# A change to a kernel

A Trainium2 kernel in raw Bass. Each change is traced through the code before it is run; then its result is given, and at the end why.

## The inputs

From the reference program:

~~~python
kernel_name = 'mk_decoder_preln_d2_seqx_r8_1ef056'
~~~

The reference program's inputs, by name, type and shape:

~~~text
x: float32 [4, 256, 128]
ctx_1024: float32 [4, 256, 128]
mask_BxS2_bk0: bool [4, 256]
L0_attn_in_proj_w: float32 [128, 772]
L0_attn_conv_w: float32 [512, 1, 4]
L0_attn_conv_b: float32 [512]
L0_attn_dt_bias: float32 [4]
L0_attn_A_log: float32 [4]
L0_attn_D: float32 [4]
L0_attn_norm_w: float32 [256]
L0_attn_out_proj_w: float32 [256, 128]
L0_xattn_ln_x_w: float32 [128]
L0_xattn_ln_x_b: float32 [128]
L0_xattn_ln_l_w: float32 [128]
L0_xattn_ln_l_b: float32 [128]
L0_xattn_Wq: float32 [128, 512]
L0_xattn_Wkv: float32 [128, 1024]
L0_xattn_q_scale: float32 [64]
L0_xattn_k_scale: float32 [64]
L0_xattn_Wo: float32 [512, 128]
L0_xattn_ln_o_w: float32 [128]
L0_xattn_ln_o_b: float32 [128]
L0_ffn_wf: float32 [128, 128]
L0_ffn_uf: float32 [128, 128]
L0_ffn_bf: float32 [128]
L0_ffn_wi: float32 [128, 128]
L0_ffn_ui: float32 [128, 128]
L0_ffn_bi: float32 [128]
L0_ffn_wc: float32 [128, 128]
L0_ffn_uc: float32 [128, 128]
L0_ffn_bc: float32 [128]
L0_ffn_wo: float32 [128, 128]
L0_ffn_uo: float32 [128, 128]
L0_ffn_bo: float32 [128]
L0_ffn_in_c: float32 [128]
L1_attn_qw: float16 [128, 128]
L1_attn_kw: float16 [128, 128]
L1_attn_vw: float16 [128, 128]
L1_attn_ow: float16 [128, 128]
L1_xattn_wq: float32 [128, 128]
L1_xattn_wk: float32 [128, 128]
L1_xattn_wv: float32 [128, 128]
L1_xattn_wo: float32 [128, 128]
L1_ffn_gate_w: float32 [16, 128]
L1_ffn_ws_in: float32 [128, 128]
L1_ffn_vs_in: float32 [128, 128]
L1_ffn_ws_out: float32 [128, 128]
L1_ffn_e_win: float32 [16, 128, 64]
L1_ffn_e_vin: float32 [16, 128, 64]
L1_ffn_e_wout: float32 [16, 64, 128]
~~~

## The kernel

This version passes the check below. Parts that the changes do not touch are left out, as marked.

~~~python
from contextlib import ExitStack
import concourse.bass as bass
from concourse import mybir
F32 = mybir.dt.float32
F16 = mybir.dt.float16
BF16 = mybir.dt.bfloat16
U8 = mybir.dt.uint8
U32 = mybir.dt.uint32
I32 = mybir.dt.int32
ALU = mybir.AluOpType
ACT = mybir.ActivationFunctionType
AX = mybir.AxisListType
P = 128
B = 4
S = 256
D = 128
NT = B * S // P
# ... lines 18 to 21 left out
XH = 8
XD = 64
XC = 4
AH = 16
AD = 8
TOPC = 5
E = 16
TOPE = 4
HC = 9
PADE = E + 4
SPEC_M = [("in_w", 772), ("conv_w", 16), ("conv_b", 4), ("dt_bias", 4), ("a_log", 4), ("skip", 2), ("norm_w", 2), ("out_w", 256)]
SPEC_X = [("lnx_w", 1), ("lnx_b", 1), ("lnl_w", 1), ("lnl_b", 1), ("q_scale", 1), ("k_scale", 1), ("wq", 512), ("wkv", 1024), ("wo", 512),
          ("lno_w", 128), ("lno_b", 128), ("q_scale_row", 64), ("k_scale_row", 64)]
SPEC_F = [("wf", 128), ("uf", 128), ("wi", 128), ("ui", 128), ("wc", 128), ("uc", 128), ("wo", 128), ("uo", 128),
          ("bf", 1), ("bi", 1), ("bc", 1), ("bo", 1), ("in_c", 1)]
SPEC_A = [("qw", 128), ("kw", 128), ("vw", 128), ("ow", 128)]
SPEC_C = [("wq", 128), ("wk", 128), ("wv", 128), ("wo", 128)]
SPEC_E = [("gate", 16), ("ws_in", 128), ("vs_in", 128), ("e_win", 1024), ("e_vin", 1024), ("w_out", 1152)]
SPEC_K = [("ident", 128), ("ones", 128), ("tri", 128), ("gmask", 384), ("dft", 768), ("idft", 512), ("keep", 1), ("sixteen", 1),
          ("jmod", 8), ("bd", 128), ("permute", 128)]
SPEC_R = [("cos", 256), ("sin", 256)]
SPEC_H = [("ident", 128), ("selq1", 512), ("selq2", 512), ("selk1", 512), ("selk2", 512)]
SPEC_B = [("ident", 128), ("mask_row", 128), ("mask_col", 128), ("expand", 1024)]
# ... lines 45 to 47 left out
    at, out = 0, {}
# ... lines 49 to 55 left out
        self.number = {}
    def add(self, key):
        assert key not in self.number, key
        self.number[key] = len(self.number)
        return self.number[key]
def decoder(nc, io, stages=6):
    ctx = ExitStack()
    with ctx:
# ... lines 64 to 68 left out
        for_act, for_vec = Uses(0), Uses(4)
        def pbank(uses, key, n=512):
            b = uses.first + uses.number[key] % 4
            return ps[:, b * 512:b * 512 + n]
        w_m, w_x, w_f = sb("w_m", [P, width(SPEC_M)]), sb("w_x", [P, width(SPEC_X)]), sb("w_f", [P, width(SPEC_F)])
        w_k = sb("w_k", [P, width(SPEC_K)])
        M, X0, F, K = columns(w_m, SPEC_M), columns(w_x, SPEC_X), columns(w_f, SPEC_F), columns(w_k, SPEC_K)
        ident = K["ident"]
# ... lines 77 to 79 left out
        uT = [sb(f"uT{i}", [P, B, S]) for i in range(2)]
# ... lines 81 to 88 left out
        XTOP = 13664
        WA = 24128
        WB = 12800
        regA, regB = sb("regA", [P, WA]), sb("regB", [P, WB])
        class Carve:
            def __init__(self, region, size, at=0):
                self.region, self.size, self.at = region, size, at
            def f32(self, n):
                a = self.region[:, self.at:self.at + n]
                self.at += n
                assert self.at <= self.size, (self.at, self.size)
                return a
            def f16(self, n):
                return self.f32(n // 2).bitcast(F16)
            def bf16(self, n):
                return self.f32(n // 2).bitcast(BF16)
# ... lines 105 to 149 left out
        A1, C1, R, KH, KB = columns(w_a, SPEC_A), columns(w_c, SPEC_C), columns(w_r, SPEC_R), columns(w_h, SPEC_H), columns(w_b, SPEC_B)
        above = a.at
# ... lines 152 to 167 left out
        mneg = a.f16(2 * 2 * 4 * 128).rearrange("p (v q j c) -> p v q j c", v=2, q=2, j=4)
        oc1 = a.f32(2 * 256).rearrange("p (v n) -> p v n", v=2)
        or1 = a.f32(2 * 256).rearrange("p (v q n) -> p v q n", v=2, q=2)
        rec1 = a.f32(B * 32).rearrange("p (b q h) -> p b q h", b=B, q=2)
# ... lines 172 to 178 stand in the diff
        top = a.f32(B * 8).rearrange("p (b n) -> p b n", b=B)
        topi = a.f32(B * 8).rearrange("p (b n) -> p b n", b=B).bitcast(U32)
        topf = a.f32(B * 8).rearrange("p (b n) -> p b n", b=B)
        tope = a.f32(B * 8).rearrange("p (b n) -> p b n", b=B)
        ntop = a.f32(B)
        tsum = a.f32(B)
        trec = a.f32(B)
        delta = a.f32(B * 8).rearrange("p (b n) -> p b n", b=B)
        deli = a.f32(B * 8).rearrange("p (b n) -> p b n", b=B).bitcast(U32)
        delm = a.f32(B * 8).rearrange("p (b n) -> p b n", b=B).bitcast(U32)
        delf = a.f32(B * 8).rearrange("p (b n) -> p b n", b=B)
        hit = a.f32(B * 5 * 8).rearrange("p (b k j) -> p b k j", b=B, k=5)
        hitw = a.f32(B * 5 * 8).rearrange("p (b k j) -> p b k j", b=B, k=5)
        roll = a.f32(B * 8).rearrange("p (b j) -> p b j", b=B)
        mbd = a.f32(B * 128).rearrange("p (b h j) -> p b h j", b=B, h=16)
        place = a.f32(B * 512).rearrange("p (b t h r) -> p b t h r", b=B, t=2, h=2)
        a = Carve(regA, XTOP)
        hid = a.f32(HC * 1024).rearrange("p (c t) -> p c t", c=HC)
        sil = a.f32(2 * 512).rearrange("p (v n) -> p v n", v=2)
        hmul = a.f32(2 * 512).rearrange("p (v n) -> p v n", v=2)
        gex = a.f32(NT * E).rearrange("p (t e) -> p t e", t=NT)
        gde = a.f32(NT * E).rearrange("p (t e) -> p t e", t=NT)
        gpad = a.f32(NT * PADE).rearrange("p (t e) -> p t e", t=NT)
        grep = a.f32(NT * PADE).rearrange("p (t e) -> p t e", t=NT)
        gtop = a.f32(NT * 8).rearrange("p (t e) -> p t e", t=NT)
        gfind = a.f32(NT * 8).rearrange("p (t e) -> p t e", t=NT)
        gsum = a.f32(NT)
        grec = a.f32(NT)
        comb = a.f32(NT * E).rearrange("p (t e) -> p t e", t=NT)
        comr = a.f32(2 * NT * E).rearrange("p (v t e) -> p v t e", v=2, t=NT)
        comb3 = a.bf16(NT * 48).rearrange("p (t s e) -> p t s e", t=NT, s=3)
        combT = a.bf16(1024)
        bb = Carve(regB, WB)
        w_e = bb.f32(width(SPEC_E))
        G = columns(w_e, SPEC_E)
        va1 = bb.f32(NT * AH * 32).rearrange("p (t h n) -> p t h n", t=NT, h=AH)
        kr = bb.f32(2 * 512).rearrange("p (h b n) -> p h b n", h=2, b=B)
        vr = bb.f32(2 * 512).rearrange("p (h b n) -> p h b n", h=2, b=B)
        vo = bb.f32(1024).rearrange("p (b n) -> p b n", b=B)
        pr = bb.f32(3 * 512).rearrange("p (f n) -> p f n", f=3)
        names = ["x_in", "m_in", "k_in", "c_in", "xw_in", "f_in", "a_in", "h_in", "r_in", "b_in", "c1_in", "e_in", "mask_in", "stored"]
        x_in, m_in, k_in, c_in, xw_in, f_in, a_in, h_in, r_in, b_in, c1_in, e_in, mask_in, stored = [sem(n) for n in names]
        act_full, act_free, vec_full, vec_free = sem("act_full"), sem("act_free"), sem("vec_full"), sem("vec_free")
# ... lines 222 to 270 left out
        for step, s, tile in ORDER:
# ... lines 272 to 274 left out
        for n in range(4 * B + 4):
            b, i = n // 4, n % 4
            if b + 1 < B:
                AORDER.append(("row", b + 1, i))
# ... lines 279 to 283 left out
                AORDER.append(("back", (n - 2) // 4, (n - 2) % 4))
            if b + 1 < B and i == 3:
                AORDER.append(("stack", b + 1, 0))
            if n >= 4 and i == 2:
# ... lines 288 to 295 stand in the diff
        den_ready, decay_ready, msq_ready, rms_ready = sem("den_ready"), sem("decay_ready"), sem("msq_ready"), sem("rms_ready")
        sq_ready, ssq_ready, rnk_ready = sem("sq_ready"), sem("ssq_ready"), sem("rnk_ready")
        val_ones, vac_mask, shift_ready = sem("val_ones"), sem("vac_mask"), sem("shift_ready")
# ... lines 299 to 301 left out
        place_zero, prod_ready, mbd_ready, corr_diff, corr_exp = sem("place_zero"), sem("prod_ready"), sem("mbd_ready"), sem("corr_diff"), sem("corr_exp")
        gpad_set, comb_ready = sem("gpad_set"), sem("comb_ready")
        res_ready, rest_ready = sem("res_ready"), sem("rest_ready")
        @block.tensor
        def _(pe):
            def act_bank(key):
                n = for_act.add(key)
                if n >= 4:
                    pe.wait_ge(act_free, n - 3)
                return pbank(for_act, key)
            def vec_bank(key):
                n = for_vec.add(key)
                if n >= 4:
                    pe.wait_ge(vec_free, n - 3)
                return pbank(for_vec, key)
            def act_has(key):
                pe.wait_ge(act_free, for_act.number[key] + 1)
            def vec_has(key):
                pe.wait_ge(vec_free, for_vec.number[key] + 1)
            def rows_turn(k, b):
                pe.wait_ge(ln_rows, 4 * k + b + 1)
                t = act_bank(("uT", k, b))
                for hf in range(2):
                    last = pe.transpose(t[:, hf * P:(hf + 1) * P], urow[ROW[k]][:, 2 * b + hf, :], ident)
                last.then_inc(act_full, 1)
            def values(s, tile):
                if s == 0:
                    act_has(("uT", 1, tile // 2))
                else:
                    vec_has(("uT", 2, tile // 2))
# ... lines 332 to 334 left out
            def head_rows(s, tile):
                u = UNIT[s, tile]
                if s == 0:
                    act_has(("uT", 1, tile // 2))
                else:
                    vec_has(("uT", 2, tile // 2))
                t = vec_bank(("kr", u))
                w = X0["wq"] if s == 2 else X0["wkv"][:, 0:512]
                pe.matmul(t, (uT[0] if s else cnT)[:, tile // 2, tile % 2 * P:(tile % 2 + 1) * P], w, start=True, stop=True).then_inc(vec_full, 1)
            def head_turn(s, tile):
# ... lines 345 to 349 left out
                last.then_inc(act_full, 1)
                if s == 2:
                    t = act_bank(("qT", u)).bitcast(F16)
                    for c in range(XC):
                        last = pe.transpose(t[:, c * P:(c + 1) * P], parts[:, u % 2, 1024 + c * P:1024 + (c + 1) * P], ident16)
                    last.then_inc(act_full, 1)
            def corr_rows(name, b):
                t = act_bank(("cr", name, b))
                for hf in range(2):
# ... lines 359 to 370 stand in the diff
            pe.wait_ge(m_in, 16)
            act_has(("uT", 0, B - 1))
            t = vec_bank("dt")
            for tile in range(NT):
                last = pe.matmul(t[:, tile * MH:(tile + 1) * MH], uT[0][:, tile // 2, tile % 2 * P:(tile % 2 + 1) * P],
                                 M["in_w"][:, 768:772], start=True, stop=True)
            last.then_inc(vec_full, 1)
            for kind, b, c in ORDER:
                h = c
                if kind == "in":
                    t = vec_bank(("in", b, c)) if c >= 2 else act_bank(("in", b, c))
                    pe.matmul(t, M["in_w"][:, c * P:(c + 1) * P], uT[0][:, 2 * b:2 * b + 2, :], start=True, stop=True)\
                      .then_inc(vec_full if c >= 2 else act_full, 1)
                elif kind == "cum":
# ... lines 385 to 388 left out
                    pe.matmul(t[:, :, 1, :], K["ones"], da[:, 0::2, :], start=False, stop=True).then_inc(vec_full, 1)
# ... lines 390 to 406 left out
                elif kind == "front":
                    pe.wait_ge(conv_ready, 4 * (b // 2) + 2)
                    t = vec_bank(("xrow", b))
                    for hf in range(2):
                        for c in range(2):
                            at = b * S + hf * P
# ... lines 413 to 452 left out
                elif kind == "sim":
# ... lines 454 to 457 left out
                    at = b % 2 * S
# ... lines 459 to 464 left out
                elif kind == "pv":
# ... lines 466 to 472 left out
                    at = h % 2 * 64
# ... lines 474 to 477 left out
                    last.then_inc(vec_full, 1)
                elif kind == "result":
# ... lines 480 to 485 left out
                    last.then_inc(vec_full, 1)
                elif kind == "corr_rows":
                    if b == "k" and h == 0:
                        pe.wait_ge(c1_in, 16)
                    corr_rows(b, h)
                elif kind == "corr_vo":
                    act_has(("cr", "v", B - 1))
                    for bp in range(2):
                        t = act_bank(("vo", bp))
                        for i in range(2):
                            for hf in range(2):
                                at = (2 * i + hf) * P
                                last = pe.matmul(t[:, at:at + P], vr[:, hf, 2 * bp + i, :], C1["wo"], start=True, stop=True)
# ... lines 499 to 505 stand in the diff
                    for hf in range(2):
                        last = pe.transpose(t[:, hf * P:(hf + 1) * P], urow[ROW[3]][:, 2 * b + hf, :], ident)
                    last.then_inc(vec_full, 1)
                elif kind == "gates":
                    if b == 0:
                        pe.wait_ge(f_in, 16)
                    vec_has(("uT", 3, b))
                    fi, g = act_bank(("fi", b)), act_bank(("g", b))
# ... lines 514 to 519 left out
                    last.then_inc(act_full, 2)
# ... lines 521 to 563 left out
            for kind, b, i in AORDER:
# ... lines 565 to 612 left out
                elif kind == "pv":
# ... lines 614 to 621 left out
                    last.then_inc(act_full, 1)
                elif kind == "back":
# ... lines 624 to 627 left out
                    last.then_inc(vec_full, 1)
                elif kind == "turn":
                    vec_has(("aback", b, 3))
                    t = act_bank(("oT1", b))
                    for qt in range(2):
                        last = pe.transpose(t[:, qt * P:(qt + 1) * P], or1[:, b % 2, qt, :], ident)
                    last.then_inc(act_full, 1)
                else:
                    act_has(("oT1", b))
                    t = vec_bank(("out4", b))
                    for qt in range(2):
                        last = pe.matmul(t[:, qt * P:(qt + 1) * P], oT1[:, b % 2, qt * P:(qt + 1) * P], wa32[:, 384:512], start=True, stop=True)
# ... lines 640 to 711 stand in the diff
            steps = 0
            def after(ins):
                nonlocal steps
                steps += 1
                ins.then_inc(act_step, 1)
                act.wait_ge(act_step, steps)
            def full(key):
                act.wait_ge(act_full, for_act.number[key] + 1)
            def vec_bank_full(key):
                act.wait_ge(vec_full, for_vec.number[key] + 1)
            def vec_bank_read(key):
                act.wait_ge(vec_free, for_vec.number[key] + 1)
            def copy_out(key, dst, src, scale=1.0):
                full(key)
                act.activation(dst, src, ACT.Copy, scale=scale).then_inc(act_free, 1)
            def copy_uT(k, b):
                copy_out(("uT", k, b), uT[ROW[k]][:, b, :], pbank(for_act, ("uT", k, b), S))
            def values(s, tile):
# ... lines 730 to 732 left out
                act.activation(dst, pbank(for_act, key).rearrange("p (c s d) -> p c s d", c=XC, s=2), ACT.Copy,
                               scale=maskf[:, tile:tile + 1] if s == 0 else 1.0).then_inc(act_free, 1)
# ... lines 735 to 740 left out
            def head_lead(s, tile):
# ... lines 742 to 748 left out
                if s == 2:
                    rows = sqr[:, u % 2, :].rearrange("p (h d) -> p h d", h=XH).unsqueeze(2).broadcast_to([P, XH, 2, XD])
                    dst = parts[:, u % 2, 0:1024].rearrange("p (h s d) -> p h s d", h=XH, s=2)
                else:
                    rows = sqr[:, u % 2, :].rearrange("p (c s d) -> p c s d", c=XC, s=2)
                    dst = parts[:, u % 2, 0:1024].rearrange("p (c s d) -> p c s d", c=XC, s=4)[:, :, 0::3, :]
                act.activation(dst, rows, ACT.Copy).then_inc(lead_parts, 1)
            def head_turned(s, tile):
                u = UNIT[s, tile]
                at = (tile % 4 if s else tile) * P
# ... lines 759 to 761 left out
            def corr_rows(name, b):
                copy_out(("cr", name, b), {"q": qr, "k": kr, "v": vr}[name][:, :, b, :],
                         pbank(for_act, ("cr", name, b), 256).rearrange("p (h n) -> p h n", h=2))
# ... lines 765 to 858 left out
            for p in range(2):
# ... lines 860 to 863 left out
                for k in range(2):
                    act.wait_ge(rope_ready, 2 * p + k + 1)
                    act.activation(qh[:, k, 0, p * 512:(p + 1) * 512], rot[:, k, 0, :], ACT.Copy).then_inc(lead_ready, 1)
# ... lines 867 to 869 left out
            for kind, b, i in AORDER:
# ... lines 871 to 875 left out
                elif kind == "col":
                    for part in range(3):
                        key = ("col", b, i, part)
                        full(key)
                        act.activation(pT1[:, n % 3, part * 512:(part + 1) * 512], pbank(for_act, key), ACT.Exp, scale=1.0 / 11.3125)\
                           .then_inc(act_free, 1)
                elif kind == "pv":
                    if n >= 2:
                        vec_bank_full(("aback", (n - 2) // 4, (n - 2) % 4))
                    copy_out(("apv", b, i), oc1[:, n % 2, :], pbank(for_act, ("apv", b, i), 256))
                elif kind == "turn":
                    if b >= 2:
                        vec_bank_full(("out4", b - 2))
# ... lines 889 to 915 stand in the diff
                        vec_bank_read(used[-2])
                    act.activation(sil[:, len(used) % 2, :], pbank(for_act, key), ACT.Silu).then_inc(act_free, 1)
                    used.append(("cw" if c < 8 else "vin", p, c))
        @block.vector
        def _(vec):
            steps = 0
            def after(ins):
                nonlocal steps
                steps += 1
                ins.then_inc(vec_step, 1)
                vec.wait_ge(vec_step, steps)
            def full(key):
                vec.wait_ge(vec_full, for_vec.number[key] + 1)
            def own(key):
                vec.wait_ge(vec_free, for_vec.number[key] + 1)
            def act_read(key):
                vec.wait_ge(act_free, for_act.number[key] + 1)
            def var(k, b, src):
                vec.bn_stats(stats[:, k, 2 * b, :], src[:, 2 * b, :])
                after(vec.bn_stats(stats[:, k, 2 * b + 1, :], src[:, 2 * b + 1, :]))
                vec.bn_aggr(mv[:, k, 2 * b, :], stats[:, k, 2 * b, :])
                vec.bn_aggr(mv[:, k, 2 * b + 1, :], stats[:, k, 2 * b + 1, :]).then_inc(ln_var, 1)
            def rows(k, b, src):
                vec.wait_ge(ln_rstd, 4 * k + b + 1)
                for t in (2 * b, 2 * b + 1):
                    last = vec.tensor_scalar(urow[ROW[k]][:, t, :], src[:, t, :], mv[:, k, t, 0:1], rstd[:, k, t:t + 1],
                                             ALU.subtract, ALU.mult)
                last.then_inc(ln_rows, 1)
            def residual(key, b):
                full(key)
                xb = x[:, 2 * b:2 * b + 2, :]
                vec.tensor_tensor(xb, xb, pbank(for_vec, key, 256).rearrange("p (t n) -> p t n", t=2), ALU.add).then_inc(vec_free, 1)
                own(key)
# ... lines 949 to 980 left out
                vec.tensor_tensor(row, pbank(for_vec, ("kr", u)).rearrange("p (h d) -> p h d", h=XH),
                                  rnk[:, s, tile, :].unsqueeze(2).broadcast_to([P, XH, XD]), ALU.mult).then_inc(vec_free, 1)
# ... lines 983 to 1037 left out
                    vec.tensor_tensor(gm, pbank(for_vec, ("G", b), 384), K["gmask"], ALU.mult).then_inc(vec_free, 1)
# ... lines 1039 to 1163 left out
            for kind, b, i in AORDER:
                n = 4 * b + i
                if kind == "row":
                    for part in range(3):
# ... lines 1168 to 1170 left out
                        vec.tensor_reduce(dst, pbank(for_vec, key).rearrange("p (j k) -> p j k", j=heads), AX.X, ALU.max).then_inc(vec_free, 1)
                    if i == 3:
                        own(key)
                        if b >= 2:
                            vec.wait_ge(act_full, for_act.number[("st2", b - 2, 1)] + 1)
# ... lines 1176 to 1179 left out
                elif kind == "back":
                    key = ("aback", b, i)
                    full(key)
                    t = pbank(for_vec, key, 256).rearrange("p (q j n) -> p q j n", q=2, j=4)
                    d = rec1[:, b, :, 4 * i:4 * i + 4].unsqueeze(3)
                    after(vec.reciprocal(d, t[:, :, :, AD:AD + 1]))
                    o = or1[:, b % 2, :, :].rearrange("p q (j i d) -> p q j i d", j=4, i=4)[:, :, :, i, :]
                    vec.tensor_tensor(o, t[:, :, :, 0:AD], d.broadcast_to([P, 2, 4, AD]), ALU.mult).then_inc(vec_free, 1)
                elif kind == "out":
                    residual(("out4", b), b)
                    var(5, b, x)
# ... lines 1191 to 1265 stand in the diff
                    act_read(("hin", p, c))
                    if c == 8:
                        vec.tensor_tensor(o, sil[:, n % 2, :], pbank(for_vec, ("vin", p, c)), ALU.mult).then_inc(vec_free, 1)
                    else:
                        vec.tensor_tensor(hmul[:, n % 2, :], sil[:, n % 2, :], pbank(for_vec, ("vin", p, c)), ALU.mult).then_inc(vec_free, 1)
                        full(("cw", p, c))
# ... lines 1272 to 1278 stand in the diff
        def _(pool):
            steps = 0
            def after(ins):
                nonlocal steps
                steps += 1
                ins.then_inc(pool_step, 1)
                pool.wait_ge(pool_step, steps)
            def root(dst, tmp, src, n, eps, done):
                after(pool.tensor_scalar(tmp, src, eps, None, ALU.add))
                pool.tensor_tensor(dst, tmp, half[:, 0:n], ALU.pow).then_inc(done, 1)
            def norm_root(k, b):
                pool.wait_ge(ln_var, 4 * k + b + 1)
                root(rstd[:, k, 2 * b:2 * b + 2], rtmp[:, k, 2 * b:2 * b + 2], mv[:, k, 2 * b:2 * b + 2, 1], 2, EPS, ln_rstd)
# ... lines 1292 to 1326 left out
            for b in range(B):
                norm_root(4, b)
            for n in range(4):
                pool.wait_ge(lead_ready, n + 1)
                p, k = n // 2, n % 2
                pool.tensor_tensor(qh[:, k, 1, p * 512:(p + 1) * 512], rot[:, k, 0, :], qh[:, k, 0, p * 512:(p + 1) * 512], ALU.subtract)\
                    .then_inc(rest_ready, 1)
            after(pool.memset(mneg, 0.0))
            pool.sem_inc(mneg_zero, 1)
            pool.memset(va1[:, :, :, 2 * AD:32], 0.0)
# ... lines 1337 to 1350 stand in the diff
                                   (mask8, "mask", mask_in), (w_f, "f", f_in)):
                sp.dma_start(dst[:], io[src]).then_inc(done, 16)
            sp.wait_ge(ln_var, 4 * 2 + B)
            for dst, src, done in ((w_c, "c", c1_in), (w_a, "a", a_in), (w_r, "r", r_in), (w_h, "h", h_in), (w_b, "b", b_in)):
                sp.dma_start(dst, io[src]).then_inc(done, 16)
            if stages >= 6:
                sp.wait_ge(vec_full, for_vec.number[("out1", B - 1)] + 1)
                sp.dma_start(w_e, io["e"]).then_inc(e_in, 16)
            for b in range(B):
                sp.wait_ge(res_ready, b + 1 if stages >= 6 else 4)
                sp.dma_start(io["out"][:, 2 * b:2 * b + 2, :], x[:, 2 * b:2 * b + 2, :]).then_inc(stored, 16)
            sp.wait_ge(stored, 16 * B)
def program(nc, arrays, stages=6):
# ... lines 1364 to 1371 left out
def kernel(**inputs):
# ... lines 1373 to 1377 left out
    def pack(spec, parts):
        cols = []
# ... lines 1380 to 1383 left out
        return np.ascontiguousarray(np.concatenate(cols, axis=1))
# ... lines 1385 to 1402 left out
    corr = pack(SPEC_C, {n: w["L1_xattn_" + n] for n, _ in SPEC_C})
# ... lines 1404 to 1417 left out
    dft = np.stack([cos, sin_mid, cos_mid], axis=1).reshape(2, P, 3, P).transpose(1, 0, 2, 3)
# ... lines 1419 to 1453 left out
~~~

## The check

Each version is built for the chip and then run in the instruction-level simulator with its race detector on. The run must end, and the outputs must be finite and agree with the reference within bounds. A version can fail by a data race, a semaphore race, a deadlock, NaN or inf, wrong values, a read of memory that it has not written, or a refusal by the build. The simulator fills memory that was never written with NaN and refuses most reads of bytes that still belong to an earlier tile.

## Change 1, to the kernel above

~~~diff
--- before.py
+++ after.py
@@ -172,7 +172,7 @@
         a = Carve(regA, WA, above)
         oT1 = a.f32(2 * 256).rearrange("p (v n) -> p v n", v=2)
         pT1 = a.f32(3 * 1536).rearrange("p (v n) -> p v n", v=3)
-        a = Carve(regA, XTOP)
+        a = Carve(regA, WA, above)
         qr = a.f32(2 * 512).rearrange("p (h b n) -> p h b n", h=2, b=B)
         sab = a.f32(2 * 512).rearrange("p (f n) -> p f n", f=2)
         prod = a.f32(2 * 512).rearrange("p (f n) -> p f n", f=2)
@@ -288,8 +288,13 @@
                 AORDER.append(("turn", b - 1, 0))
             if n >= 4 and i == 3:
                 AORDER.append(("out", b - 1, 0))
-        EORDER = [("up", 0, 8), ("turn", 0, 0)] + [("up", 0, c) for c in range(8)] + [("up", 1, c) for c in (8, 0, 1, 2)]
-        EORDER += [("down", 0, 0), ("down", 0, 1)] + [("up", 1, c) for c in range(3, 8)] + [("down", 1, 2), ("down", 1, 3)]
+        EORDER = [(step, p, 0) for step, p in (
+            ("rows5", 0), ("turn5", 0), ("rows5", 1), ("queries", 0), ("turn5", 1), ("spectra", 0), ("queries", 1), ("delays", 0),
+            ("spectra", 1), ("weights", 0), ("delays", 1), ("mix", 0), ("weights", 1), ("out5", 0), ("mix", 1), ("rows6", 0), ("out5", 1),
+            ("turn6", 0), ("rows6", 1))]
+        EORDER += [("up", 0, 8), ("choice", 0, 0), ("turn6", 1, 0)] + [("up", 0, c) for c in range(4)] + [("choice", 1, 0)]
+        EORDER += [("up", 0, c) for c in range(4, 8)] + [("up", 1, c) for c in (8, 0, 1)] + [("down", 0, 0), ("down", 0, 1)]
+        EORDER += [("up", 1, c) for c in range(2, 8)] + [("down", 1, 2), ("down", 1, 3)]
         da_ready, conv_ready, w_ready, gated, ysq_ready = sem("da_ready"), sem("conv_ready"), sem("w_ready"), sem("gated"), sem("ysq_ready")
         tap_ready, lead_parts, parts_ready, q_scaled, ident16_set = sem("tap_ready"), sem("lead_parts"), sem("parts_ready"), sem("q_scaled"), sem("ident16_set")
         dt_abs, dt_log, ea_ready = sem("dt_abs"), sem("dt_log"), sem("ea_ready")
@@ -359,12 +364,12 @@
                     src = (uT[1] if name == "q" else cT)[:, b, hf * P:(hf + 1) * P]
                     last = pe.matmul(t[:, hf * P:(hf + 1) * P], src, C1["w" + name], start=True, stop=True)
                 last.then_inc(act_full, 1)
-            def spectrum(name, f):
-                t = act_bank(("fk", f)) if name == "k" else vec_bank(("fq", f))
+            def spectrum(f):
+                t = act_bank(("fk", f))
                 for hf in range(2):
                     at = hf * 384 + f * P
-                    last = pe.matmul(t, K["dft"][:, at:at + P], (kr if name == "k" else qr)[:, hf, :, :], start=(hf == 0), stop=(hf == 1))
-                last.then_inc(act_full if name == "k" else vec_full, 1)
+                    last = pe.matmul(t, K["dft"][:, at:at + P], kr[:, hf, :, :], start=(hf == 0), stop=(hf == 1))
+                last.then_inc(act_full, 1)
             pe.wait_ge(k_in, 16)
             for b in range(B):
                 rows_turn(0, b)
@@ -499,7 +504,7 @@
                         last.then_inc(act_full, 1)
                 elif kind == "corr_spectra":
                     for f in range(3):
-                        spectrum("k", f)
+                        spectrum(f)
                 elif kind == "turn3":
                     pe.wait_ge(ln_rows, 4 * 3 + b + 1)
                     t = vec_bank(("uT", 3, b))
@@ -640,72 +645,82 @@
                     last.then_inc(vec_full, 1)
             if stages < 5:
                 return
-            for b in range(B):
-                rows_turn(5, b)
-            for b in range(B):
-                act_has(("uT", 5, b))
-                corr_rows("q", b)
-            act_has(("cr", "q", B - 1))
-            for f in range(2):
-                spectrum("q", f)
-            for bp in range(2):
-                t = vec_bank(("corr", bp))
-                pe.wait_ge(prod_ready, 1)
-                for b in range(2):
-                    at = (2 * bp + b) * P
-                    pe.matmul(t[:, b * S:(b + 1) * S], prod[:, 0, at:at + P], K["idft"][:, 0:S], start=True, stop=False)
-                    last = pe.matmul(t[:, b * S:(b + 1) * S], prod[:, 1, at:at + P], K["idft"][:, S:2 * S], start=False, stop=True)
-                last.then_inc(vec_full, 1)
-            pe.wait_ge(mbd_ready, 1)
-            t = act_bank("mix")
-            for b in range(B):
-                last = pe.matmul(t[:, b * P:(b + 1) * P], mbd[:, b, :, :].rearrange("p h j -> p (h j)"), K["permute"], start=True, stop=True)
-            last.then_inc(act_full, 1)
-            act_has("mix")
-            for b in range(B):
-                t = vec_bank(("out5", b))
-                for tile in range(2):
-                    for hf in range(2):
-                        last = pe.matmul(t[:, tile * P:(tile + 1) * P], place[:, b, tile, hf, :], vo[:, b, hf * P:(hf + 1) * P],
-                                         start=(hf == 0), stop=(hf == 1))
-                last.then_inc(vec_full, 1)
-            if stages < 6:
-                return
-            pe.wait_ge(e_in, 16)
-            for b in range(B):
-                rows_turn(6, b)
-            act_has(("uT", 6, B - 1))
-            t = act_bank("gl")
-            for tile in range(NT):
-                last = pe.matmul(t[:, tile * E:(tile + 1) * E], uT[0][:, tile // 2, tile % 2 * P:(tile % 2 + 1) * P], G["gate"], start=True, stop=True)
-            last.then_inc(act_full, 1)
             for kind, p, c in EORDER:
-                if kind == "turn":
-                    pe.wait_ge(comb_ready, 1)
-                    t = vec_bank("cbT").bitcast(BF16)
-                    for tile in range(NT):
-                        last = pe.transpose(t[0:48, tile * P:(tile + 1) * P], comb3[:, tile, :, :].rearrange("p s e -> p (s e)"), KB["ident"])
+                pair = (2 * p, 2 * p + 1)
+                if kind in ("turn5", "turn6"):
+                    for b in pair:
+                        rows_turn(int(kind[-1]), b)
+                elif kind == "queries":
+                    for b in pair:
+                        act_has(("uT", 5, b))
+                        corr_rows("q", b)
+                elif kind == "spectra":
+                    act_has(("cr", "q", pair[1]))
+                    t = vec_bank(("fq", p))
+                    for f in range(2):
+                        for hf in range(2):
+                            at = hf * 384 + f * P
+                            last = pe.matmul(t[:, f * S:(f + 1) * S], K["dft"][:, at:at + P], qr[:, hf, 2 * p:2 * p + 2, :],
+                                             start=(hf == 0), stop=(hf == 1))
                     last.then_inc(vec_full, 1)
+                elif kind == "delays":
+                    t = vec_bank(("corr", p))
+                    pe.wait_ge(prod_ready, p + 1)
+                    for b in range(2):
+                        at = (2 * p + b) * P
+                        pe.matmul(t[:, b * S:(b + 1) * S], prod[:, 0, at:at + P], K["idft"][:, 0:S], start=True, stop=False)
+                        last = pe.matmul(t[:, b * S:(b + 1) * S], prod[:, 1, at:at + P], K["idft"][:, S:2 * S], start=False, stop=True)
+                    last.then_inc(vec_full, 1)
+                elif kind == "mix":
+                    pe.wait_ge(mbd_ready, p + 1)
+                    t = act_bank(("mix", p))
+                    for b in pair:
+                        last = pe.matmul(t[:, b % 2 * P:(b % 2 + 1) * P], mbd[:, b, :, :].rearrange("p h j -> p (h j)"), K["permute"],
+                                         start=True, stop=True)
+                    last.then_inc(act_full, 1)
+                elif kind == "out5":
+                    act_has(("mix", p))
+                    for b in pair:
+                        t = vec_bank(("out5", b))
+                        for tile in range(2):
+                            for hf in range(2):
+                                last = pe.matmul(t[:, tile * P:(tile + 1) * P], place[:, b, tile, hf, :], vo[:, b, hf * P:(hf + 1) * P],
+                                                 start=(hf == 0), stop=(hf == 1))
+                        last.then_inc(vec_full, 1)
                 elif kind == "up":
+                    if c == 8:
+                        if p == 0:
+                            pe.wait_ge(e_in, 16)
+                        act_has(("uT", 6, pair[1]))
+                        t = act_bank(("gl", p))
+                        for tile in range(4):
+                            last = pe.matmul(t[:, tile * E:(tile + 1) * E], uT[0][:, 2 * p + tile // 2, tile % 2 * P:(tile % 2 + 1) * P],
+                                             G["gate"], start=True, stop=True)
+                        last.then_inc(act_full, 1)
                     w1, w3 = (G["e_win"][:, c * P:(c + 1) * P], G["e_vin"][:, c * P:(c + 1) * P]) if c < 8 else (G["ws_in"], G["vs_in"])
                     t = act_bank(("hin", p, c))
                     pe.matmul(t, w1, uT[0][:, 2 * p:2 * p + 2, :], start=True, stop=True).then_inc(act_full, 1)
                     t = vec_bank(("vin", p, c))
                     pe.matmul(t, w3, uT[0][:, 2 * p:2 * p + 2, :], start=True, stop=True).then_inc(vec_full, 1)
                     if c < 8:
-                        vec_has("cbT")
+                        vec_has(("cbT", p))
                         t = vec_bank(("cw", p, c))
                         pe.matmul(t, KB["expand"][0:48, c * P:(c + 1) * P], combT[0:48, p * 512:(p + 1) * 512], start=True, stop=True)\
                           .then_inc(vec_full, 1)
-                else:
-                    b = c
-                    vec_has(("cw", b // 2, 7))
-                    t = vec_bank(("out6", b))
+                elif kind == "choice":
+                    pe.wait_ge(comb_ready, p + 1)
+                    t = vec_bank(("cbT", p)).bitcast(BF16)
+                    for tile in range(4):
+                        last = pe.transpose(t[0:48, tile * P:(tile + 1) * P], comb3[:, 4 * p + tile, :, :].rearrange("p s e -> p (s e)"), KB["ident"])
+                    last.then_inc(vec_full, 1)
+                elif kind == "down":
+                    vec_has(("cw", p, 7))
+                    t = vec_bank(("out6", c))
                     for hf in range(2):
-                        at = b * S + hf * P
-                        for c in range(HC):
-                            last = pe.matmul(t[:, hf * P:(hf + 1) * P], hid[:, c, at:at + P], G["w_out"][:, c * P:(c + 1) * P],
-                                             start=(c == 0), stop=(c == HC - 1))
+                        at = c * S + hf * P
+                        for k in range(HC):
+                            last = pe.matmul(t[:, hf * P:(hf + 1) * P], hid[:, k, at:at + P], G["w_out"][:, k * P:(k + 1) * P],
+                                             start=(k == 0), stop=(k == HC - 1))
                     last.then_inc(vec_full, 1)
         @block.scalar
         def _(act):
@@ -889,27 +904,31 @@
                     copy_out(("oT1", b), oT1[:, b % 2, :], pbank(for_act, ("oT1", b), 256))
             if stages < 5:
                 return
-            for b in range(B):
-                copy_uT(5, b)
-            for b in range(B):
-                corr_rows("q", b)
-            act.wait_ge(corr_diff, 1)
-            act.activation(tope[:, :, 0:TOPC], delta[:, :, 0:TOPC], ACT.Exp).then_inc(corr_exp, 1)
-            full("mix")
-            act.wait_ge(place_zero, 1)
-            mix = pbank(for_act, "mix").rearrange("p (b t g) -> p b t g", b=B, t=2)
-            for hf in range(2):
-                last = act.activation(place[:, :, :, hf, hf::2], mix, ACT.Copy)
-            last.then_inc(act_free, 1)
-            if stages < 6:
-                return
-            for b in range(B):
-                copy_uT(6, b)
-            full("gl")
-            act.activation(gex, pbank(for_act, "gl", NT * E).rearrange("p (t e) -> p t e", t=NT), ACT.Exp, scale=-1.0).then_inc(act_free, 1)
             used = []
             for kind, p, c in EORDER:
-                if kind == "up":
+                pair = (2 * p, 2 * p + 1)
+                if kind in ("turn5", "turn6"):
+                    for b in pair:
+                        copy_uT(int(kind[-1]), b)
+                elif kind == "queries":
+                    for b in pair:
+                        corr_rows("q", b)
+                elif kind == "weights":
+                    act.wait_ge(corr_diff, p + 1)
+                    act.activation(tope[:, 2 * p:2 * p + 2, 0:TOPC], delta[:, 2 * p:2 * p + 2, 0:TOPC], ACT.Exp).then_inc(corr_exp, 1)
+                elif kind == "mix":
+                    full(("mix", p))
+                    if p == 0:
+                        act.wait_ge(place_zero, 1)
+                    mix = pbank(for_act, ("mix", p), 256).rearrange("p (b t g) -> p b t g", b=2, t=2)
+                    for hf in range(2):
+                        last = act.activation(place[:, 2 * p:2 * p + 2, :, hf, hf::2], mix, ACT.Copy)
+                    last.then_inc(act_free, 1)
+                elif kind == "up":
+                    if c == 8:
+                        full(("gl", p))
+                        act.activation(gex[:, 4 * p:4 * p + 4, :], pbank(for_act, ("gl", p), 4 * E).rearrange("p (t e) -> p t e", t=4), ACT.Exp,
+                                       scale=-1.0).then_inc(act_free, 1)
                     key = ("hin", p, c)
                     full(key)
                     if len(used) >= 2:
@@ -1191,75 +1210,80 @@
             if stages < 5:
                 vec.sem_inc(res_ready, 4)
                 return
-            for b in range(B):
-                rows(5, b, x)
-            act_read(("fk", 2))
-            full(("fq", 0))
-            full(("fq", 1))
-            aq, bq = pbank(for_vec, ("fq", 0)), pbank(for_vec, ("fq", 1))
-            vec.tensor_tensor(sab[:, 0, :], aq, pr[:, 0, :], ALU.mult)
-            after(vec.scalar_tensor_tensor(out=sab[:, 1, :], in0=bq, scalar=K["keep"], in1=pr[:, 1, :], op0=ALU.mult, op1=ALU.mult))
-            after(vec.tensor_tensor(prod[:, 0, :], sab[:, 0, :], sab[:, 1, :], ALU.add))
-            vec.scalar_tensor_tensor(out=sab[:, 0, :], in0=aq, scalar=K["keep"], in1=pr[:, 1, :], op0=ALU.mult, op1=ALU.mult).then_inc(vec_free, 1)
-            vec.tensor_tensor(sab[:, 1, :], bq, pr[:, 2, :], ALU.mult).then_inc(vec_free, 1)
-            own(("fq", 1))
-            vec.tensor_tensor(prod[:, 1, :], sab[:, 1, :], sab[:, 0, :], ALU.subtract).then_inc(prod_ready, 1)
-            for bp in range(2):
-                key = ("corr", bp)
-                full(key)
-                for b in (2 * bp, 2 * bp + 1):
-                    c = pbank(for_vec, key)[:, b % 2 * S:(b % 2 + 1) * S]
-                    after(vec.max(top[:, b, :], c))
-                    last = vec.max_index(topi[:, b, :], top[:, b, :], c)
-                last.then_inc(vec_free, 1)
-            own(("corr", 1))
-            vec.tensor_tensor(delta[:, :, 0:TOPC], top[:, :, 0:TOPC], top[:, :, 0:1].broadcast_to([P, B, TOPC]), ALU.subtract).then_inc(corr_diff, 1)
-            after(vec.tensor_scalar(delm, topi, 7, None, ALU.bitwise_and))
-            after(vec.tensor_copy(delf, delm))
-            after(vec.tensor_tensor(hit, delf[:, :, 0:TOPC].unsqueeze(3).broadcast_to([P, B, TOPC, 8]),
-                                    K["jmod"].unsqueeze(1).unsqueeze(1).broadcast_to([P, B, TOPC, 8]), ALU.is_equal))
-            vec.wait_ge(corr_exp, 1)
-            after(vec.tensor_reduce(tsum, tope[:, :, 0:TOPC], AX.X, ALU.add))
-            vec.reciprocal(trec, tsum)
-            after(vec.tensor_tensor(hitw, hit, tope[:, :, 0:TOPC].unsqueeze(3).broadcast_to([P, B, TOPC, 8]), ALU.mult))
-            after(vec.tensor_reduce(roll, hitw.rearrange("p b k j -> p b j k"), AX.X, ALU.add))
-            after(vec.tensor_tensor(roll, roll, trec.unsqueeze(2).broadcast_to([P, B, 8]), ALU.mult))
-            for b in range(B):
-                last = vec.tensor_tensor(mbd[:, b, :, :], roll[:, b, :].unsqueeze(1).broadcast_to([P, 16, 8]),
-                                         K["bd"].rearrange("p (h j) -> p h j", h=16), ALU.mult)
-            last.then_inc(mbd_ready, 1)
-            for b in range(B):
-                residual(("out5", b), b)
-                var(6, b, x)
-            if stages < 6:
-                vec.sem_inc(res_ready, 4)
-                return
-            for b in range(B):
-                rows(6, b, x)
-            act_read("gl")
-            after(vec.tensor_scalar(gde, gex, 1.0, None, ALU.add))
-            vec.wait_ge(gpad_set, 1)
-            after(vec.reciprocal(gpad[:, :, 0:E], gde))
-            for t in range(NT):
-                last = vec.max(gtop[:, t, :], gpad[:, t, :])
-            after(last)
-            vec.tensor_copy(gfind[:, :, 0:TOPE], gtop[:, :, 0:TOPE])
-            after(vec.tensor_reduce(gsum, gtop[:, :, 0:TOPE], AX.X, ALU.add))
-            for t in range(NT):
-                vec.match_replace(grep[:, t, :], gfind[:, t, :], gpad[:, t, :], 0.0)
-            after(vec.reciprocal(grec, gsum))
-            after(vec.tensor_tensor(comb, gpad[:, :, 0:E], grep[:, :, 0:E], ALU.subtract))
-            after(vec.tensor_tensor(comb, comb, grec.unsqueeze(2).broadcast_to([P, NT, E]), ALU.mult))
-            after(vec.tensor_copy(comb3[:, :, 0, :], comb))
-            after(vec.tensor_tensor(comr[:, 0], comb, comb3[:, :, 0, :], ALU.subtract))
-            after(vec.tensor_copy(comb3[:, :, 1, :], comr[:, 0]))
-            after(vec.tensor_tensor(comr[:, 1], comr[:, 0], comb3[:, :, 1, :], ALU.subtract))
-            vec.tensor_copy(comb3[:, :, 2, :], comr[:, 1]).then_inc(comb_ready, 1)
             n = 0
             for kind, p, c in EORDER:
-                if kind == "turn":
-                    full("cbT")
-                    vec.tensor_copy(combT[0:48, :], pbank(for_vec, "cbT").bitcast(BF16)[0:48, :]).then_inc(vec_free, 1)
+                pair = (2 * p, 2 * p + 1)
+                two, tiles = slice(2 * p, 2 * p + 2), slice(4 * p, 4 * p + 4)
+                if kind in ("rows5", "rows6"):
+                    for b in pair:
+                        rows(int(kind[-1]), b, x)
+                elif kind == "spectra":
+                    key, cols = ("fq", p), slice(p * S, (p + 1) * S)
+                    full(key)
+                    if p == 0:
+                        act_read(("fk", 2))
+                    aq, bq = pbank(for_vec, key)[:, 0:S], pbank(for_vec, key)[:, S:2 * S]
+                    vec.tensor_tensor(sab[:, 0, cols], aq, pr[:, 0, cols], ALU.mult)
+                    after(vec.scalar_tensor_tensor(out=sab[:, 1, cols], in0=bq, scalar=K["keep"], in1=pr[:, 1, cols], op0=ALU.mult, op1=ALU.mult))
+                    after(vec.tensor_tensor(prod[:, 0, cols], sab[:, 0, cols], sab[:, 1, cols], ALU.add))
+                    vec.scalar_tensor_tensor(out=sab[:, 0, cols], in0=aq, scalar=K["keep"], in1=pr[:, 1, cols], op0=ALU.mult, op1=ALU.mult)
+                    vec.tensor_tensor(sab[:, 1, cols], bq, pr[:, 2, cols], ALU.mult).then_inc(vec_free, 1)
+                    own(key)
+                    vec.tensor_tensor(prod[:, 1, cols], sab[:, 1, cols], sab[:, 0, cols], ALU.subtract).then_inc(prod_ready, 1)
+                elif kind == "delays":
+                    key = ("corr", p)
+                    full(key)
+                    for b in pair:
+                        row = pbank(for_vec, key)[:, b % 2 * S:(b % 2 + 1) * S]
+                        after(vec.max(top[:, b, :], row))
+                        last = vec.max_index(topi[:, b, :], top[:, b, :], row)
+                    last.then_inc(vec_free, 1)
+                    own(key)
+                    vec.tensor_tensor(delta[:, two, 0:TOPC], top[:, two, 0:TOPC], top[:, two, 0:1].broadcast_to([P, 2, TOPC]), ALU.subtract)\
+                       .then_inc(corr_diff, 1)
+                    after(vec.tensor_scalar(delm[:, two, :], topi[:, two, :], 7, None, ALU.bitwise_and))
+                    after(vec.tensor_copy(delf[:, two, :], delm[:, two, :]))
+                    after(vec.tensor_tensor(hit[:, two], delf[:, two, 0:TOPC].unsqueeze(3).broadcast_to([P, 2, TOPC, 8]),
+                                            K["jmod"].unsqueeze(1).unsqueeze(1).broadcast_to([P, 2, TOPC, 8]), ALU.is_equal))
+                elif kind == "weights":
+                    vec.wait_ge(corr_exp, p + 1)
+                    after(vec.tensor_reduce(tsum[:, two], tope[:, two, 0:TOPC], AX.X, ALU.add))
+                    vec.reciprocal(trec[:, two], tsum[:, two])
+                    after(vec.tensor_tensor(hitw[:, two], hit[:, two], tope[:, two, 0:TOPC].unsqueeze(3).broadcast_to([P, 2, TOPC, 8]), ALU.mult))
+                    after(vec.tensor_reduce(roll[:, two], hitw[:, two].rearrange("p b k j -> p b j k"), AX.X, ALU.add))
+                    after(vec.tensor_tensor(roll[:, two], roll[:, two], trec[:, two].unsqueeze(2).broadcast_to([P, 2, 8]), ALU.mult))
+                    for b in pair:
+                        last = vec.tensor_tensor(mbd[:, b, :, :], roll[:, b, :].unsqueeze(1).broadcast_to([P, 16, 8]),
+                                                 K["bd"].rearrange("p (h j) -> p h j", h=16), ALU.mult)
+                    last.then_inc(mbd_ready, 1)
+                elif kind == "out5":
+                    for b in pair:
+                        residual(("out5", b), b)
+                        var(6, b, x)
+                elif kind == "choice":
+                    act_read(("gl", p))
+                    after(vec.tensor_scalar(gde[:, tiles], gex[:, tiles], 1.0, None, ALU.add))
+                    vec.wait_ge(gpad_set, 1)
+                    after(vec.reciprocal(gpad[:, tiles, 0:E], gde[:, tiles]))
+                    for t in range(4 * p, 4 * p + 4):
+                        last = vec.max(gtop[:, t, :], gpad[:, t, :])
+                    after(last)
+                    vec.tensor_copy(gfind[:, tiles, 0:TOPE], gtop[:, tiles, 0:TOPE])
+                    after(vec.tensor_reduce(gsum[:, tiles], gtop[:, tiles, 0:TOPE], AX.X, ALU.add))
+                    for t in range(4 * p, 4 * p + 4):
+                        vec.match_replace(grep[:, t, :], gfind[:, t, :], gpad[:, t, :], 0.0)
+                    after(vec.reciprocal(grec[:, tiles], gsum[:, tiles]))
+                    share, rest = comb[:, tiles], comr[:, :, tiles]
+                    after(vec.tensor_tensor(share, gpad[:, tiles, 0:E], grep[:, tiles, 0:E], ALU.subtract))
+                    after(vec.tensor_tensor(share, share, grec[:, tiles].unsqueeze(2).broadcast_to([P, 4, E]), ALU.mult))
+                    after(vec.tensor_copy(comb3[:, tiles, 0, :], share))
+                    after(vec.tensor_tensor(rest[:, 0], share, comb3[:, tiles, 0, :], ALU.subtract))
+                    after(vec.tensor_copy(comb3[:, tiles, 1, :], rest[:, 0]))
+                    after(vec.tensor_tensor(rest[:, 1], rest[:, 0], comb3[:, tiles, 1, :], ALU.subtract))
+                    vec.tensor_copy(comb3[:, tiles, 2, :], rest[:, 1]).then_inc(comb_ready, 1)
+                    key = ("cbT", p)
+                    full(key)
+                    vec.tensor_copy(combT[0:48, p * 512:(p + 1) * 512], pbank(for_vec, key, 256).bitcast(BF16)[0:48, :]).then_inc(vec_free, 1)
                 elif kind == "up":
                     o = hid[:, c, p * 512:(p + 1) * 512]
                     full(("vin", p, c))
@@ -1272,7 +1296,7 @@
                         own(("vin", p, c))
                         vec.tensor_tensor(o, hmul[:, n % 2, :], pbank(for_vec, ("cw", p, c)), ALU.mult).then_inc(vec_free, 1)
                     n += 1
-                else:
+                elif kind == "down":
                     residual(("out6", c), c)
                     vec.sem_inc(res_ready, 1)
         @block.gpsimd
@@ -1337,14 +1361,15 @@
             pool.memset(va1[:, :, :, AD:2 * AD], 1.0).then_inc(va1_ones, 1)
             if stages < 5:
                 return
-            pool.wait_ge(vec_full, for_vec.number[("out4", B - 1)] + 1)
-            pool.memset(place, 0.0).then_inc(place_zero, 1)
-            for k in range(5, stages + 1):
-                for b in range(B):
-                    norm_root(k, b)
-                if k == 6:
-                    pool.memset(gpad[:, :, E:PADE], -1.0)
-                    pool.memset(gfind[:, :, TOPE:8], -1.0).then_inc(gpad_set, 1)
+            for b in range(B):
+                norm_root(5, b)
+            after(pool.memset(place, 0.0))
+            pool.sem_inc(place_zero, 1)
+            after(pool.memset(gpad[:, :, E:PADE], -1.0))
+            after(pool.memset(gfind[:, :, TOPE:8], -1.0))
+            pool.sem_inc(gpad_set, 1)
+            for b in range(B):
+                norm_root(6, b)
         @block.sync
         def _(sp):
             for dst, src, done in ((x, "x", x_in), (w_k, "k", k_in), (w_m, "m", m_in), (cx, "ctx", c_in), (w_x, "xw", xw_in),
~~~

### Trace

1. The hunks in order, with what each touches.
- Carve hunk: `qr`, `sab`, `prod`, `top` ... `place` move from offset 0 of regA to `above`, over `oT1` and `pT1`.
- EORDER hunk: it now covers stages 5 and 6 in halves, with the kinds rows5, turn5, queries, spectra, delays, weights, mix, out5, rows6, turn6, up, choice, down.
- `spectrum` keeps only the key side.
- PE: stages 5 and 6 become one loop. New bank keys are `("fq", p)`, `("mix", p)`, `("gl", p)` and `("cbT", p)`. Waits are `prod_ready` p+1, `mbd_ready` p+1 and `comb_ready` p+1.
- ACT: the same order, with `corr_diff` p+1, and `gl` read inside up with c == 8.
- DVE: the same order, with kind choice reading `("gl", p)`.
- Pool: the `out4` wait is removed. Norm roots for 5 come first, then the `place`, `gpad` and `gfind` memsets, then roots for 6.

2. Does the moved carve fit? The moved buffers take 3072 (`qr`, `sab`, `prod`) + 128 + 12 + 128 + 320 + 32 + 512 + 2048 = 6252 words. `assert self.at <= self.size` bounds it by WA = 24128. The value of `above` stands in lines left out, so the total cannot be formed; `pT1` already proves above + 5120 ≤ 24128. Nothing printed shows an overflow.

3. Do the moved buffers hit live data? `oT1` takes above+0..512 and `pT1` above+512..5120. `qr` takes above+0..1024 and `place` above+4204..6252. ACT writes `qr` only after `full(("cr", "q", 0))`. That matmul follows every stage 4 matmul on PE, and the Trainium skill's TensorE page says matmuls complete in program order. The readers of `oT1` and `pT1` are therefore done. DVE's first `sab` write waits on `fq` 0, which is later still.

4. Does Pool's `place` memset lose its order when the `out4` wait goes? `norm_root(5, 3)` has `pool.wait_ge(ln_var, 24)`. The 24th increment comes from `var(5, 3, x)`, which follows `residual(("out4", b), b)` with its `full(key)`. So the memset still follows the last `out4`. The `gpad` and `gfind` memsets, at offsets 11520 and above, follow the same wait. `after(...)` followed by `sem_inc` signals only after completion.

5. DVE's counting semaphores. `ln_rows` gets rows5 b=0,1, rows5 b=2,3, then rows6 b=0,1 and b=2,3, giving 21..28, as `rows_turn` expects. `ln_var` gets 25,26 in out5 0 and 27,28 in out5 1. Pool's roots for 6 follow in the same order. rows6 0 on DVE stands after out5 0, so its rstd can arrive.

6. The stage 5 cycle, by hand.
- PE takes turn5 0 after rows5 0, queries 0, and turn5 1 after rows5 1. Then come spectra 0, queries 1 and delays 0, which waits `prod_ready` 1 from DVE spectra 0.
- PE spectra 1 needs `cr q 3`, and ACT queries 1 precedes ACT weights 0.
- DVE delays 0 gives `corr_diff` 1, ACT gives `corr_exp` 1, and DVE weights 0 gives `mbd_ready` 1.
- PE delays 1 needs `prod_ready` 2 from DVE spectra 1, which is earlier on DVE. PE mix 0 follows, then ACT mix 0.
- DVE delays 1 gives `corr_diff` 2, ACT weights 1 gives `corr_exp` 2, and DVE weights 1 gives `mbd_ready` 2 before DVE out5 0.
- PE out5 0 and mix 1 can proceed, and so can out5 1.
No engine waits on an item that stands later in EORDER. The bank numbers also agree: vec is fq0, corr0, fq1, corr1, out5 0.., freed in that order. Act is uT5 0,1, cr 0,1, uT5 2,3, cr 2,3, mix 0, mix 1, uT6 0,1, also freed in order.

7. Same-engine hazards in the halved DVE code. In spectra, `sab[:, 0, cols]` is rewritten only after `after(...)` on the `prod` add, and `own(key)` covers both operands of the subtract. In delays, `after(vec.max(...))` precedes `max_index`, and `own(key)` precedes `delta`. In weights, `trec` is covered by the later `after` steps. In choice, `reciprocal(grec)` under `after` stands behind the match_replaces. All are ordered.

8. Stage 6, first part: the printed tail of EORDER is up(0,8), choice 0, turn6 1, up(0,0..3), choice 1, up(0,4..7), up(1,8), up(1,0), up(1,1), down 0, down 1, up(1,2..7), down 2, down 3. At up(0,8), PE waits `e_in`, then issues `gl` 0, `hin` and `vin`. ACT does Exp on `gl` 0, then Silu. DVE takes `vin`, then in choice 0 passes `act_read(("gl", 0))`, computes and raises `comb_ready` to 1. PE passes `pe.wait_ge(comb_ready, 1)` and transposes, and DVE copies `combT`. The bitcast operand is pbank 256 words, that is 512 bf16 columns, matching 4 tiles × 128. This trip completes.

9. Middle trip: turn6 1 needs ln_rows 27 and 28, which DVE's rows6 1 gave before up(0,8). up(0,0..3) needs `vec_has(("cbT", 0))`, which is given. PE, ACT and DVE all reach choice 1.

10. Who produces `gl` 1 before choice 1? DVE starts choice 1 with `act_read(("gl", p))`, which is `vec.wait_ge(act_free, for_act.number[("gl", 1)] + 1)`. The key exists when DVE is traced, because the whole PE program was traced first; no KeyError results. On PE the only writer is `t = act_bank(("gl", p))` under `if kind == "up"` and `if c == 8`, so for p = 1 it is at ("up", 1, 8). That entry stands after ("choice", 1, 0) and after up(0,4..7).

11. Can PE get there? PE's choice 1 begins with `pe.wait_ge(comb_ready, 2)`. The second `comb_ready` increment is the last step of DVE's choice 1 arithmetic, behind the `act_read`. So PE waits for DVE, and DVE waits for `act_free` to count `gl` 1.

12. Could `act_free` reach that count by other releases? Between the `hin` of up(0,3) and `gl` 1 in act numbering stand `hin` (0,4)..(0,7). ACT skips kind choice and waits in `full(("hin", 0, 4))`, a bank PE has not issued. With N the number of ("hin",0,3), `act_free` stops at N+1. `gl` 1 has number N+5, so DVE needs N+6. The count cannot be met, and the three engines stand still. Pool has finished, and sync waits on `res_ready` 1, which is never given.

13. Remaining places: down 0 reads `cw` (0,7) and would be ordered by `vec_has`. The `res_ready` waits use b + 1. Neither is reached.

14. Weighing: carve, memsets and stage 5 order show no fault on the printed lines. The only open item is the unseen value of `above`. The cycle at choice 1 (PE on `comb_ready` ≥ 2, DVE on the release of `gl` 1, ACT on `hin` (0,4)) holds on every schedule. The forecast is a hang in stage 6, before any output is stored.

Verdict before the run: it deadlocks (chance of passing: 3 in 100).

### Result

The version deadlocked.

~~~text
DeadlockException: Deadlock detected!
simulate(): machine quiescent with 6 timeline(s) still parked — deadlock:
  Core 0: DVE waits for ACT, ACT waits for PE, PE waits for DVE.
  Core 0: DVE is stuck at I-4783 (TensorScalarPtr, kernel.py:1265): act_free (Sem115) is 263 and must be >= 268. ACT I-3518 (Activation, kernel.py:936) would add 1, but comes 1 instruction after I-3517, where ACT is stuck; 13 more instructions would add to it.
  Core 0: ACT is stuck at I-3517 (EventSemaphore, just before kernel.py:936): act_full (Sem114) is 263 and must be >= 264. PE I-2518 (Matmult, kernel.py:702) would add 1, but comes 5 instructions after I-2512, where PE is stuck; 13 more instructions would add to it.
  Core 0: PE is stuck at I-2512 (EventSemaphore, just before kernel.py:714): comb_ready (Sem166) is 1 and must be >= 2. DVE I-4814 (TensorCopy, kernel.py:1283) would add 1, but comes 20 instructions after I-4783, where DVE is stuck.
  Core 0: SP is stuck at I-5228 (DMACopy, kernel.py:1386): res_ready (Sem167) is 0 and must be >= 1. DVE I-4859 (EventSemaphore, just before kernel.py:966) would add 1, but comes 49 instructions after I-4783, where DVE is stuck; 3 more instructions would add to it.
  Core 0: PL is stuck at I-5250 (EventSemaphore, just after kernel.py:1312): barrier_Pool_Activation_PE_DVE_SP_gather (Sem96) is 0 and must be >= 4. ACT I-5241 (Drain, just after kernel.py:936) would add 1, but comes 30 instructions after I-3517, where ACT is stuck; 3 more instructions would add to it.
~~~

## Trying a fix

Steps 10 to 12 found this. DVE is parked in choice 1, with `act_free` 263 of 268; ACT in `full(("hin", 0, 4))`, with `act_full` 263 of 264; PE at `comb_ready`, 1 of 2. `EORDER` must put ("up", 1, 8), which issues `gl` 1, before ("choice", 1, 0).

~~~diff
--- before.py
+++ after.py
@@ -293,6 +293,6 @@
             ("spectra", 1), ("weights", 0), ("delays", 1), ("mix", 0), ("weights", 1), ("out5", 0), ("mix", 1), ("rows6", 0), ("out5", 1),
             ("turn6", 0), ("rows6", 1))]
-        EORDER += [("up", 0, 8), ("choice", 0, 0), ("turn6", 1, 0)] + [("up", 0, c) for c in range(4)] + [("choice", 1, 0)]
-        EORDER += [("up", 0, c) for c in range(4, 8)] + [("up", 1, c) for c in (8, 0, 1)] + [("down", 0, 0), ("down", 0, 1)]
+        EORDER += [("up", 0, 8), ("choice", 0, 0), ("turn6", 1, 0)] + [("up", 0, c) for c in range(4)] + [("up", 1, 8), ("choice", 1, 0)]
+        EORDER += [("up", 0, c) for c in range(4, 8)] + [("up", 1, c) for c in (0, 1)] + [("down", 0, 0), ("down", 0, 1)]
         EORDER += [("up", 1, c) for c in range(2, 8)] + [("down", 1, 2), ("down", 1, 3)]
         da_ready, conv_ready, w_ready, gated, ysq_ready = sem("da_ready"), sem("conv_ready"), sem("w_ready"), sem("gated"), sem("ysq_ready")
~~~

PE now issues `gl` 1, `hin` and `vin` of ("up", 1, 8) before it waits for `comb_ready` 2, and its inputs come from turn6 1, already passed. All engines walk the same list, so bank numbers, `used` and `n` stay in step, and every up keeps its place once. The new risk is a race or a wrong value in stage 6 that the hang hid, or in the moved carve, where `above` is unseen. The printed waits cover both, so a pass is likely. Chance of passing: 90 in 100.

The patched version passed the check.

The run confirms that stage 6 completes with ("up", 1, 8) before choice 1; the patched version was not run on a chip. The patch cures the fault and keeps the halves, but DVE now handles that up before choice 1, where `gl` alone was needed. The "must" in the first paragraph of this section is therefore too strong: by the printed waits, moving the `gl` blocks of PE and ACT to the turn6 branches would also put `gl` 1 before choice 1, but that was not run. The forecast's "every up keeps its place" is false: ("up", 1, 8) moved. "All engines walk the same list" holds for PE, ACT and DVE only. "The printed waits cover both" guesses at `above`.

## Why change 1 failed

The deciding rule comes from the code, and the message confirms it: each queue runs its waits in order, so a wait whose increments lie behind it in a cycle is never met. Before the change, `gl` was one bank for all eight tiles, issued and read ahead of the `EORDER` loops. A chip would hang too; the Trainium skill's page on debugging hangs lists an unsatisfiable set of semaphore waits as a usual cause.

The trace in hindsight. The forecast was right, and by the right cause. Steps 10 to 12 decided it. Their count agrees with the message, with `("hin", 0, 3)` as N = 262.

Step 13 is false where it says "down 0 reads `cw` (0,7)". The matmuls of down read `hid` and `G["w_out"]`; `vec_has(("cw", p, 7))` waits for the DVE instruction that reads that bank and writes the last part of `hid` for that half. Its "Neither is reached" is false for the `res_ready` waits: SP is parked at the first of them, with 0 of 1, as step 12 says.

Step 2 rested on the left-out value of `above`. The build reached simulation, so the `Carve` assert held. The memory moves of steps 3 and 4 and the stage 5 order also stand in the patched version, which passed. No second fault showed.

To carry over. When stages are split into halves and merged into one order list that several engines walk, check for each half that the entry holding its producer stands before the entry holding its consumer, above all where the producer is nested inside another kind's branch. A producer that stands later hangs the kernel only where an engine that it needs must first pass a wait that depends on the stalled consumer, as PE's wait on `comb_ready` does here.
